# A change to a kernel

A Trainium2 kernel in raw Bass. Each change is traced through the code before it is run; then its result is given, and at the end why.

## The inputs

The reference program's inputs, by name, type and shape:

~~~text
x: float32 [8, 256, 1024]
itok_B_0_2: int32 [8]
condB_thresholds: float32 [8]
condB_deltas: float32 [8]
condB_zeropoints: float32 [8]
itok_B_3_7: int32 [8]
L0_cond_W: float32 [1024, 1024]
L0_cond_lora_A: float32 [5, 1024, 32]
L0_cond_lora_B_w: float32 [1024, 32]
L2_cond_weight: float32 [8, 1024, 1024]
L3_cond_A: float32 [8, 1024, 16]
L3_cond_B: float32 [8, 16, 1024]
~~~

## The kernel

This version passes the check below. Parts that the changes do not touch are left out, as marked.

~~~python
from contextlib import ExitStack
import concourse.bass as bass
import numpy as np
from concourse import mybir
ALU = mybir.AluOpType
ACT = mybir.ActivationFunctionType
F32 = mybir.dt.float32
F32R = mybir.dt.float32r
F8 = mybir.dt.float8e5
I8 = mybir.dt.int8
I32 = mybir.dt.int32
P = 128
B, S, D = 8, 256, 1024
T = D // P
BW = T * S
HW = BW // 2
CW = BW // 4
HALF = T // 2
QUAD = 32
R0 = 32
R3 = 16
G = 8
TOP_LEVEL = 63.0
ROUND = 12582912.0
# ... lines 25 to 31 stand in the diff
LAST_ORDER = (0, 3, 1, 2)
UNITS = ((0, 0, HW), (0, HW, HW)) + tuple((b, 0, BW) for b in range(1, B - 1))\
    + tuple((B - 1, first * S, (end - first) * S) for first, end in zip(PARTS, PARTS[1:]))
LAST = len(UNITS) - len(PARTS) + 1
# ... lines 36 to 42 stand in the diff
        def ps(name, shape):
            return ctx.enter_context(nc.psum_tensor(name, shape, F32))
        def sem(name):
# ... lines 46 to 52 stand in the diff
        x2 = sb("x2", [P, SLOTS, BW], F32)
        quant = sb("quant", [P, BW], F32)
        magnitude = sb("magnitude", [P, BW], F32)
        cand = sb("cand", [P, CANDS, BW], F32)
        mask = sb("mask", [P, MASKS, BW], F8)
        x3 = sb("x3", [P, BW], F32)
# ... lines 59 to 86 stand in the diff
        l2_ps = ps("l2_ps", [P, 2, CW])
        l3_ps = ps("l3_ps", [P, CW])
        bx_ps = ps("bx_ps", [P, CW])
        ids_loaded = sem("ids_loaded")
        params_loaded = sem("params_loaded")
        b0_loaded = sem("b0_loaded")
        w0_loaded = [sem(f"w0_loaded{o}") for o in range(T)]
        x_loaded = [sem(f"x_loaded{h}") for h in range(2)]
# ... lines 95 to 101 stand in the diff
        ident_zeroed = sem("ident_zeroed")
        ident_ready = sem("ident_ready")
        sums_zeroed = sem("sums_zeroed")
        sums_ready = sem("sums_ready")
        fold_ready = sem("fold_ready")
        param_step = sem("param_step")
# ... lines 108 to 110 left out
        w0_split_done = sem("w0_split_done")
        b0_hi_done = sem("b0_hi_done")
# ... lines 113 to 118 left out
        low_parts_done = sem("low_parts_done")
        low_sum_done = sem("low_sum_done")
# ... lines 121 to 130 left out
        x2_done = sem("x2_done")
        l2_done = sem("l2_done")
        x3_done = sem("x3_done")
        a3_hi_done = sem("a3_hi_done")
        a3_split_done = sem("a3_split_done")
        bx_done = sem("bx_done")
        bx_parts_done = sem("bx_parts_done")
        bx_sum_done = sem("bx_sum_done")
# ... lines 139 to 143 left out
        def units_of(b):
            return [u for u, unit in enumerate(UNITS) if unit[0] == b]
        def x2_count(b):
            return units_of(b)[-1] + 1
        def x2_unit(u):
            b, first, n = UNITS[u]
            return x2[:, b % SLOTS, first:first + n]
        def l2_bank(b, q):
            if b == B - 1:
                return l0_ps[:, q // 2, (q % 2) * CW:(q % 2 + 1) * CW]
            return l2_ps[:, q % 2, :]
        def l3_bank(b, q):
            if b == B - 1:
                return l0_ps[:, q // 2, (q % 2) * CW:(q % 2 + 1) * CW]
            return (l3_ps[:, :], l2_ps[:, 0, :], l2_ps[:, 1, :], bx_ps[:, :])[q]
# ... lines 159 to 169 stand in the diff
        def x_pieces(b, h):
            return 2 * b + h + 3
        def w0_pieces(n):
            return n + 2
        block = ctx.enter_context(nc.Block())
        @block.sync
        def _(sp):
            def load_x(b):
                for h in range(2):
                    cols = slice(h * HW, (h + 1) * HW)
                    sp.dma_start(x_raw[:, cols], x[b, :, cols]).then_inc(x_loaded[h], 16)
            def load_a0(b):
                label = sp.value_load(label_ids[0:1, b:b + 1], min_val=0, max_val=a0.shape[0] - 1)
# ... lines 183 to 216 stand in the diff
                    sp.wait_ge(x_split_done, x_pieces(b - 1, 1))
                else:
                    sp.wait_ge(x_added, 16 * (b - ADDED))
                sp.wait_ge(low_done, b)
                load_x(b)
                load_a0(b)
            def store(b, q):
                if b < B - 1:
                    sp.wait_ge(out_done, b * 4 + q + 1)
                elif q == 3:
                    sp.wait_ge(last_out_done, 1)
                else:
                    sp.wait_ge(out_done, b * 4 + q + 1)
                sp.dma_start(out[b, q], x3[:, q * CW:(q + 1) * CW]).then_inc(out_stored[q], 16)
            sp.dma_start(x_raw[:, 0:CW], x[0, :, 0:CW]).then_inc(x_quarter_loaded, 16)
            sp.dma_start(w0_stage(0)[:, 0:CW], w0[0, :, 0:CW]).then_inc(w0_half_loaded, 16)
            sp.dma_start(x_raw[:, CW:HW], x[0, :, CW:HW]).then_inc(x_loaded[0], 16)
            sp.dma_start(w0_stage(0)[:, CW:2 * CW], w0[0, :, CW:2 * CW]).then_inc(w0_loaded[0], 16)
            sp.dma_start(x_raw[:, HW:BW], x[0, :, HW:BW]).then_inc(x_loaded[1], 16)
            sp.dma_start(label_ids[:, :], labels.rearrange("(a n) -> a n", a=1)).then_inc(ids_loaded, 16)
            sp.dma_start(adapter_ids[:, :], adapters.rearrange("(a n) -> a n", a=1)).then_inc(ids_loaded, 16)
            for n in range(1, 5):
                load_w0(n)
# ... lines 240 to 246 stand in the diff
                  .then_inc(params_loaded, 16)
            load_w0(6)
# ... lines 249 to 273 stand in the diff
        def _(pool):
            pool.memset(ident[:, :], 0.0).then_inc(ident_zeroed, 1)
            pool.wait_ge(ident_zeroed, 1)
            pool.affine_select(out=ident[:, :], in_=ident[:, :], compare_op=ALU.not_equal, fill=1.0,
                               base=0, pattern=[[-1, P]], channel_multiplier=1).then_inc(ident_ready, 1)
            pool.memset(low_sum[:, :], 0.0).then_inc(sums_zeroed, 1)
            pool.memset(bx_sum[:, :], 0.0).then_inc(sums_zeroed, 1)
# ... lines 281 to 296 stand in the diff
                act.wait_ge(diag_added, n + 1)
                act.activation(w0_hi[:, ORDER[n], :], w0_stage(n), ACT.Copy).then_inc(w0_hi_done, 1)
            def split_first_w0(h):
# ... lines 300 to 304 left out
                act.activation(w0_hi[:, 0, cols], w0_stage(0)[:, cols], ACT.Copy).then_inc(w0_hi_done, 1)
            def split_first_x(h):
                cols = slice(h * CW, (h + 1) * CW)
                act.wait_ge((x_quarter_loaded, x_loaded[0], x_loaded[1], x_loaded[1])[h], 16)
                act.activation(x_hi[:, 0, cols], x_raw[:, cols], ACT.Copy).then_inc(x_hi_done, 1)
            def split_x(b, h):
                cols = slice(h * HW, (h + 1) * HW)
# ... lines 312 to 314 left out
                act.activation(x_hi[:, b % 2, cols], x_raw[:, cols], ACT.Copy).then_inc(x_hi_done, 1)
            def negate_x(b, h):
                cols = slice(h * HW, (h + 1) * HW)
                act.wait_ge(x_hi_done, x_pieces(b, h))
                act.activation(x_lo[:, b % 2, cols], x_hi[:, b % 2, cols].bitcast(F32), ACT.Copy, scale=-1.0)\
                   .then_inc(x_neg_done, 1)
            def split_batch(b):
                split_x(b, 0)
                split_x(b, 1)
                if b >= ADDED:
                    negate_x(b, 0)
# ... lines 326 to 334 stand in the diff
                    act.wait_ge(l0_done, 2 * (b - 1))
                act.activation(low_split[:, b % 2, :], bx_ps[:, S:2 * S], ACT.Copy).then_inc(low_hi_done, 1)
            def drain_l0(b, h):
                act.wait_ge(l0_done, 2 * b + h + 1)
                if b >= SLOTS:
                    act.wait_ge(x3_done, 4 * (b - SLOTS) + 4)
                act.activation(x2[:, b % SLOTS, h * HW:(h + 1) * HW], l0_ps[:, h, :], ACT.Copy).then_inc(x0_done, 1)
            def split_a3(b):
# ... lines 343 to 354 stand in the diff
                else:
                    act.wait_ge(bx_done, b + 1)
# ... lines 357 to 362 stand in the diff
                if u > 0:
                    act.wait_ge(merged, (u - 1) * G + 1)
                    act.wait_ge(masked, u * (G - 1))
                act.activation(magnitude[:, 0:n], x2_unit(u), ACT.Abs).then_inc(mag_done, 1)
            def candidate(u, j):
                b, first, n = UNITS[u]
                c = u * G + j
                k = G - 1 - j
                if j == 0:
# ... lines 372 to 377 stand in the diff
                n = UNITS[u][2]
                m = u * (G - 1) + j - 1
                k = G - 1 - j
                if m >= MASKS:
                    before, i = divmod(m - MASKS, G - 1)
                    act.wait_ge(merged, before * G + i + 2)
                act.activation(mask[:, m % MASKS, 0:n], magnitude[:, 0:n], ACT.Relu, bias=thr_bias[:, k:k + 1],
                               scale=STEEP, saturate=False).then_inc(masked, 1)
            def between(u, j):
                s = UNITS[u][0]
                if u == 0:
                    if j == 1:
                        split_batch(1)
# ... lines 391 to 393 left out
                    if j == 5:
                        split_x(2, 0)
                        low_rank_hi(1)
# ... lines 397 to 401 left out
                elif u == 1:
                    if j == 1:
                        drain_l0(1, 0)
                    if j == 4:
                        drain_l0(1, 1)
# ... lines 407 to 433 stand in the diff
                    if j == 6:
                        split_bx(s - 1)
            def quantise(u):
                candidate(u, 0)
                take_magnitude(u)
                candidate(u, 1)
# ... lines 440 to 450 stand in the diff
            split_first_x(2)
            split_first_x(3)
# ... lines 453 to 459 stand in the diff
            split_w0(6)
            split_w0(7)
            drain_l0(0, 0)
            act.wait_ge(param_step, 6)
            for u in range(len(UNITS)):
# ... lines 465 to 467 left out
            act.wait_ge(l3_done, 4 * (B - 1) + LAST_ORDER.index(3) + 1)
            act.activation(x3[:, 3 * CW:4 * CW], l3_bank(B - 1, 3), ACT.Copy).then_inc(last_out_done, 1)
        @block.vector
        def _(dve):
            def add_diag(n):
# ... lines 473 to 478 left out
                dve.tensor_tensor(d, d, ident[:, :], ALU.add).then_inc(diag_added, 1)
            def split_w0(n):
                o = ORDER[n]
                dve.wait_ge(w0_hi_done, w0_pieces(n))
                dve.tensor_tensor(w0_lo[:, o, :], w0_stage(n), w0_hi[:, o, :].bitcast(F32),
                                  ALU.subtract).then_inc(w0_split_done, 1)
            def split_first_w0(h):
                cols = slice(h * CW, (h + 1) * CW)
                dve.wait_ge(w0_hi_done, h + 1)
                dve.tensor_tensor(w0_lo[:, 0, cols], w0_stage(0)[:, cols], w0_hi[:, 0, cols].bitcast(F32),
                                  ALU.subtract).then_inc(w0_split_done, 1)
            def split_first_x(h):
                cols = slice(h * CW, (h + 1) * CW)
                dve.wait_ge(x_hi_done, h + 1)
                dve.tensor_tensor(x_lo[:, 0, cols], x_raw[:, cols], x_hi[:, 0, cols].bitcast(F32),
                                  ALU.subtract).then_inc(x_split_done, 1)
            def split_x(b, h):
                cols = slice(h * HW, (h + 1) * HW)
                dve.wait_ge(x_hi_done, x_pieces(b, h))
                dve.tensor_tensor(x_lo[:, b % 2, cols], x_raw[:, cols], x_hi[:, b % 2, cols].bitcast(F32),
                                  ALU.subtract).then_inc(x_split_done, 1)
            def low_rank_lo(b):
                rows = slice(3 * QUAD, 4 * QUAD)
                dve.wait_ge(low_hi_done, b + 1)
                dve.tensor_tensor(low_split[rows, b % 2, :], bx_ps[rows, S:2 * S], low_split[rows, b % 2, :].bitcast(F32),
# ... lines 504 to 525 stand in the diff
                k = G - 1 - j
                t = cand[:, c % CANDS, 0:n]
                dve.wait_ge(rounded, c + 1)
                dve.tensor_scalar(t, t, -ROUND, delta[:, k:k + 1], ALU.add, ALU.mult).then_inc(scaled, 1)
            def clip(u, j):
                n = UNITS[u][2]
                c = u * G + j
                k = G - 1 - j
                t = cand[:, c % CANDS, 0:n]
                dve.wait_ge(scaled, c + 1)
                dve.tensor_scalar(t, t, lower[:, k:k + 1], upper[:, k:k + 1], ALU.max, ALU.min).then_inc(clipped, 1)
            def merge(u, j):
                n = UNITS[u][2]
                c = u * G + j
                y = quant[:, 0:n]
                t = cand[:, c % CANDS, 0:n]
                dve.wait_ge(clipped, c + 1)
                if j == 0:
                    dve.wait_ge(mag_done, u + 1)
                    if u > 0:
                        dve.wait_ge(x2_done, u)
                    dve.scalar_tensor_tensor(y, magnitude[:, 0:n], sorted_thr[:, G - 1:G], t, ALU.is_gt, ALU.mult)\
                        .then_inc(merged, 1)
                else:
                    m = u * (G - 1) + j - 1
# ... lines 551 to 553 left out
            def between(u, j):
                s = UNITS[u][0]
# ... lines 556 to 561 left out
                elif u == 1:
                    if j == 5:
                        low_rank_lo(2)
                elif s < B - 1:
# ... lines 566 to 579 left out
                elif u == LAST:
# ... lines 581 to 584 left out
                elif u == LAST + 1:
# ... lines 586 to 590 left out
            def quantise(u):
                scale(u, 0)
                clip(u, 0)
                for j in range(G):
                    if j + 1 < G:
                        scale(u, j + 1)
                    merge(u, j)
                    if j + 1 < G:
                        clip(u, j + 1)
                    between(u, j)
                dve.wait_ge(merged, (u + 1) * G)
                dve.tensor_tensor(x2_unit(u), x2_unit(u), quant[:, 0:UNITS[u][2]], ALU.add).then_inc(x2_done, 1)
# ... lines 603 to 613 stand in the diff
            split_first_w0(0)
            split_first_x(1)
# ... lines 616 to 624 left out
            split_w0(3)
            split_w0(4)
# ... lines 627 to 644 stand in the diff
            split_w0(6)
            split_w0(7)
            dve.wait_ge(param_step, 6)
            dve.wait_ge(marks_ready, 2)
            for u in range(len(UNITS)):
# ... lines 650 to 657 left out
            for q in LAST_ORDER:
# ... lines 659 to 661 left out
        def _(pe):
            def main0(b, o):
                h = o // HALF
                dst = l0_ps[:, h, (o % HALF) * S:(o % HALF + 1) * S]
# ... lines 666 to 668 left out
                parts = ((0, 2), (2, 4), (4, 6), (6, 8)) if b == 0 and o == 0 else ((0, 4), (4, 8))
                for first, end in parts:
# ... lines 671 to 673 left out
                    elif b == 0:
                        pe.wait_ge(w0_hi_done, w0_pieces(n))
                    elif o == 0 and b < ADDED:
                        pe.wait_ge(x_split_done, x_pieces(b, first // HALF))
                    elif o == 0:
                        pe.wait_ge(x_added, 16 * (b - ADDED + 1))
                    for w, v in ((w0_hi, x_hi), (w0_hi, x_lo), (w0_lo, x_hi)):
                        if b == 0 and w is w0_lo:
                            pe.wait_ge(w0_split_done, w0_pieces(n) if o > 0 or first >= HALF else 1)
                        for k in range(first, end):
                            nc.tensor.matmul(dst, w[:, o, k * P:(k + 1) * P], v[:, b % 2, k * S:(k + 1) * S],
                                             start=(o % 2 == 0 and v is x_hi and w is w0_hi and k == 0), stop=False)
            def close0(b, o):
                h = o // HALF
                dst = l0_ps[:, h, (o % HALF) * S:(o % HALF + 1) * S]
# ... lines 689 to 692 left out
                last = nc.tensor.matmul(dst, b0_split[:, o * P:(o + 1) * P], low_split[:, b % 2, :], start=False,
                                        stop=(o % 2 == 1))
                if o in (HALF - 1, T - 1):
                    last.then_inc(l0_done, 1)
            def low_rank0(b, after):
# ... lines 698 to 704 left out
                for k in range(T):
                    rows = slice(k % 4 * QUAD, (k % 4 + 1) * QUAD)
                    last = nc.tensor.matmul(bx_ps[rows, 0:S], a0_raw[:, k, :], x_raw[:, k * S:(k + 1) * S],
                                            start=(k < 4), stop=(k >= 4))
                last.then_inc(low_done, 1)
# ... lines 710 to 716 stand in the diff
                o = ORDER[i]
                if i == 0 and 0 < b < 3:
# ... lines 719 to 722 left out
                else:
# ... lines 724 to 726 left out
                        sum_low(b)
                    if i == HALF - 1:
# ... lines 729 to 765 stand in the diff
                    pe.wait_ge(low_split_done, min(b + 4, B))
                    if b == B - 1:
                        pe.wait_ge(out_done, 4 * b)
                pe.wait_ge(x3_done, b * 4 + q + 1)
                n = 4 if b < B - 1 else 2
# ... lines 771 to 783 stand in the diff
                    pe.wait_ge(bx_split_done, b + 1)
                    pe.wait_ge(a3_split_done, b + 1)
                on_x3 = b == B - 1 and q == 3
                for i in range(2):
                    o = 2 * q + i
                    last = nc.tensor.matmul(l3_bank(b, q)[:, i * S:(i + 1) * S], a3_split[:, o * P:(o + 1) * P],
                                            bx_split[:, :], start=not on_x3, stop=not on_x3 or i == 1)
                last.then_inc(l3_done, 1)
            def layer3_pair(b, q):
                if q == 0:
                    pe.wait_ge(bx_split_done, b + 1)
                    pe.wait_ge(a3_split_done, b + 1)
                for i in range(2):
                    for side in range(2):
                        o = 2 * (q + side) + i
                        rows = slice(side * P // 2, (side + 1) * P // 2)
                        last = nc.tensor.matmul(l3_bank(b, q + side)[:, i * S:(i + 1) * S],
                                                a3_split[rows, o * P:(o + 1) * P], bx_split[rows, :],
                                                start=True, stop=True)
                        if i == 1:
                            last.then_inc(l3_done, 1)
            pe.wait_ge(ident_ready, 1)
            for i in range(WARM):
                nc.tensor.matmul(l3_ps[:, 0:P], ident[:, :], ident[:, :], start=True, stop=True)
# ... lines 808 to 840 left out
            for i in range(2):
                nc.tensor.matmul(l3_bank(B - 1, 3)[:, i * S:(i + 1) * S], ident[:, :],
                                 x3[:, (T - 2 + i) * S:(T - 1 + i) * S], start=(i == 0), stop=False)
            for q in LAST_ORDER:
                layer3(B - 1, q)
def kernel(x, itok_B_0_2, condB_thresholds, condB_deltas, condB_zeropoints, itok_B_3_7, L0_cond_W,
           L0_cond_lora_A, L0_cond_lora_B_w, L2_cond_weight, L3_cond_A, L3_cond_B):
    import concourse.bacc as bacc
    from concourse.bass_utils import run_bass_kernel_spmd
    def tiles_of_weights(w):
        w = np.asarray(w)
        lead = w.shape[:-2]
        n = len(lead)
        w = w.reshape(*lead, T, P, T, P)
# ... lines 855 to 861 stand in the diff
        "x": x.reshape(B, S, T, P).transpose(0, 3, 2, 1).reshape(B, P, BW),
        "labels": np.asarray(itok_B_0_2),
        "adapters": np.asarray(itok_B_3_7),
        "thresholds": np.asarray(condB_thresholds),
        "deltas": np.asarray(condB_deltas),
        "zeropoints": np.asarray(condB_zeropoints),
# ... lines 868 to 875 stand in the diff
    nc = bacc.Bacc("TRN2", target_bir_lowering=False, num_devices=1, dynamic_dma_scratch_size=1024)
    args = [nc.dram_tensor(name, a.shape, mybir.dt.from_np(a.dtype), kind="ExternalInput").ap()
            for name, a in arrays.items()]
    out = nc.dram_tensor("out", (B, 4, P, CW), F32, kind="ExternalOutput").ap()
    build(nc, *args, out)
    got = run_bass_kernel_spmd(nc, [arrays], core_ids=[0]).results[0]["out"]
    return np.ascontiguousarray(got.reshape(B, 4, P, 2, S).transpose(0, 4, 1, 3, 2)).reshape(B, S, D)
~~~

## The check

Each version is built for the chip and then run in the instruction-level simulator with its race detector on. The run must end, and the outputs must be finite and agree with the reference within bounds. A version can fail by a data race, a semaphore race, a deadlock, NaN or inf, wrong values, a read of memory that it has not written, or a refusal by the build. The simulator fills memory that was never written with NaN and refuses most reads of bytes that still belong to an earlier tile. The race detector takes semaphore waits and drains, with what follows from them, as order. Queue order serves between TensorE's matmuls and transposes, except in the row-tile case below; on another engine it does not order a compute instruction's write after an earlier compute instruction's read, whatever the distance. It also counts as data races, when nothing orders them, two engines on one PSUM bank and 32-partition quadrant, reads included; two matmuls from different row tiles of one tiling mode into one bank and quadrant; and two Pool instructions in which different Q7 cores both read or both write the same 16 partitions, the cores being counted from each operand's start partition. A wait on an engine's compute instruction covers its earlier compute instructions. Most reads of SBUF or PSUM bytes last written under another tensor's name are refused, padding included.

## Change 1, to the kernel above

~~~diff
--- before.py
+++ after.py
@@ -25,7 +25,13 @@
 CANDS = 3
 MASKS = 2
 SLOTS = 2
-CHUNKS = 3
+EDGE = 3
+SPLIT = B - 1
+EW = EDGE * P
+EX = EDGE * S
+RING = 5
+RAW = 3
+HALVES = 4
 STEEP = 2.0 ** 60
 PARTS = (0, 4, 6, 8)
 WARM = 14
@@ -36,7 +42,7 @@
 ORDER = (0, 2, 1, 3, 4, 6, 5, 7)
 AHEAD = (22, 29, 36, 43, 50, 57, 64, 64)
 ADDED = 2
-def build(nc, x, labels, adapters, thresholds, deltas, zeropoints, w0, a0, b0, w2, b3, a3, out):
+def build(nc, x, labels, adapters, thresholds, deltas, zeropoints, w0, a0, b0, w2, b3, b3_wide, a3, out):
     with ExitStack() as ctx:
         def sb(name, shape, dt):
             return ctx.enter_context(nc.sbuf_tensor(name, shape, dt))
@@ -46,7 +52,12 @@
             return ctx.enter_context(nc.semaphore(name))
         w0_hi = sb("w0_hi", [P, T, T * P], F32R)
         w0_lo = sb("w0_lo", [P, T, T * P], F32R)
-        w2_sb = sb("w2_sb", [P, CHUNKS, 2, T * P], F32)
+        w2_sb = sb("w2_sb", [P, RING, T * P - EW], F32)
+        w2_edge = sb("w2_edge", [P, RAW, EW], F32)
+        w2_hi = sb("w2_hi", [P, HALVES, EW], F32R)
+        w2_lo = sb("w2_lo", [P, HALVES, EW], F32R)
+        x2_hi = sb("x2_hi", [P, EX], F32R)
+        x2_lo = sb("x2_lo", [P, EX], F32R)
         x_raw = sb("x_raw", [P, BW], F32)
         x_hi = sb("x_hi", [P, 2, BW], F32R)
         x_lo = sb("x_lo", [P, 2, BW], F32R)
@@ -59,28 +70,24 @@
         a0_raw = sb("a0_raw", [P, T, R0], F32)
         b0_split = sb("b0_split", [P, D], F32R)
         low_split = sb("low_split", [P, 2, S], F32R)
-        low_parts = sb("low_parts", [P, S], F32)
-        b3_sb = sb("b3_sb", [P, T, 2 * QUAD], F32)
-        bx_parts = sb("bx_parts", [P, S], F32)
-        a3_raw = sb("a3_raw", [P, D], F32)
+        parts = sb("parts", [P, S], F32)
+        b3_sb = sb("b3_sb", [P, T * QUAD], F32)
         a3_split = sb("a3_split", [P, D], F32R)
         bx_split = sb("bx_split", [P, S], F32R)
         ident = sb("ident", [P, P], F32)
-        fold = sb("fold", [P, QUAD], F32)
         low_sum = sb("low_sum", [P, P], F32)
         bx_sum = sb("bx_sum", [P, P], F32)
-        table_warmup = sb("table_warmup", [P, 1], F32)
         thr = sb("thr", [P, G], F32)
         delta = sb("delta", [P, G], F32)
         zp = sb("zp", [P, G], F32)
         sorted_thr = sb("sorted_thr", [P, G], F32)
         thr_bias = sb("thr_bias", [P, G], F32)
         inv_delta = sb("inv_delta", [P, G], F32)
-        top = sb("top", [P, G], F32)
         lower = sb("lower", [P, G], F32)
         upper = sb("upper", [P, G], F32)
-        not_bx_hi = sb("not_bx_hi", [P, 1], F32)
-        not_a3_hi = sb("not_a3_hi", [P, 1], F32)
+        marks = sb("marks", [P, 2], F32)
+        not_bx_hi = marks[:, 0:1]
+        not_a3_hi = marks[:, 1:2]
         label_ids = sb("label_ids", [1, B], I32)
         adapter_ids = sb("adapter_ids", [1, B], I32)
         l0_ps = ps("l0_ps", [P, 2, HW])
@@ -95,7 +102,15 @@
         x_quarter_loaded = sem("x_quarter_loaded")
         w0_half_loaded = sem("w0_half_loaded")
         a0_loaded = sem("a0_loaded")
-        w2_loaded = [sem(f"w2_loaded{q}") for q in range(4)]
+        w2_loaded = [sem(f"w2_loaded{o}") for o in range(T)]
+        w2_edge_loaded = [sem(f"w2_edge_loaded{o}") for o in range(T)]
+        last_w2_loaded = [sem(f"last_w2_loaded{o}") for o in range(T)]
+        w2_used = sem("w2_used")
+        w2_hi_done = sem("w2_hi_done")
+        w2_neg_done = sem("w2_neg_done")
+        w2_added = [sem(f"w2_added{o}") for o in range(T)]
+        x2_hi_done = sem("x2_hi_done")
+        x2_split_done = sem("x2_split_done")
         b3_loaded = sem("b3_loaded")
         a3_loaded = sem("a3_loaded")
         out_stored = [sem(f"out_stored{q}") for q in range(4)]
@@ -159,11 +174,31 @@
         def bx_whole(b):
             return bx_ps[:, S:2 * S] if b < B - 1 else bx_ps[:, 0:S]
         def w0_stage(n):
-            return w2_sb[:, n // 2 % CHUNKS, n % 2, :]
+            return cand[:, (n // 2 + 1) % CANDS, n % 2 * T * P:(n % 2 + 1) * T * P]
         def w2_tile(b, o):
-            if b == B - 1 and o >= T - 2:
-                return x_raw[:, (o % 2) * T * P:(o % 2 + 1) * T * P]
-            return w2_sb[:, (4 * b + o // 2) % CHUNKS, o % 2, :]
+            if b == B - 1 and o >= RING:
+                return cand[:, o - RING, HW + EW:BW]
+            return w2_sb[:, (T * b + o) % RING, :]
+        def edge_tile(b, o):
+            if b == B - 1 and o >= RING:
+                return cand[:, o - RING, HW:HW + EW]
+            if b == B - 1:
+                return x_raw[:, o * EW:(o + 1) * EW]
+            return w2_edge[:, (T * b + o) % RAW, :]
+        def w2_block(b, o, k):
+            if k < EDGE:
+                return edge_tile(b, o)[:, k * P:(k + 1) * P]
+            return w2_tile(b, o)[:, (k - EDGE) * P:(k - EDGE + 1) * P]
+        def hi_tile(b, o):
+            return w2_hi[:, (T * b + o) % HALVES, :]
+        def lo_tile(b, o):
+            return w2_lo[:, (T * b + o) % HALVES, :]
+        def a3_raw(b):
+            return x3[:, HW:BW] if b < B - 1 else quant[:, HW:BW]
+        def b3_tile(b, k, w):
+            m = b3_sb[:, :] if b < B - 1 else magnitude[:, HW:HW + T * 2 * QUAD]
+            return m[:, k * w:(k + 1) * w]
+        fold = parts[:, 0:QUAD]
         def x0_halves(u):
             b, first, n = UNITS[u]
             return 2 * b + (first + n + HW - 1) // HW
@@ -183,34 +218,49 @@
                 sp.dma_start(a0_raw[:, :, :].rearrange("p k r -> p (k r)"),
                              a0[bass.ds(label, 1)].rearrange("l p w -> p (l w)")).then_inc(a0_loaded, 16)
             def load_w0(n):
-                if n >= 2 * CHUNKS:
-                    sp.wait_ge(w0_split_done, w0_pieces(n - 2 * CHUNKS))
+                if n >= 2 * CANDS:
+                    sp.wait_ge(w0_split_done, w0_pieces(n - 2 * CANDS))
                 sp.dma_start(w0_stage(n), w0[ORDER[n]]).then_inc(w0_loaded[n], 16)
             def adapter_of(b):
                 return sp.value_load(adapter_ids[0:1, b:b + 1], min_val=0, max_val=b3.shape[0] - 1)
-            def load_w2(b, q, adapter):
-                c = 4 * b + q
-                if b == B - 1 and q == 3:
+            def load_w2(b, o, adapter):
+                n = T * b + o
+                if b == B - 1 and o >= RING:
+                    sp.wait_ge(x2_done, LAST)
+                elif n >= RING:
+                    sp.wait_ge(w2_used, n - RING + 1)
+                sp.dma_start(w2_tile(b, o), w2[bass.ds(adapter, 1), o, :, EW:T * P].rearrange("l p w -> p (l w)"))\
+                  .then_inc(w2_loaded[o] if b < B - 1 else last_w2_loaded[o], 16)
+            def load_edge(b, o, adapter):
+                n = T * b + o
+                if b == B - 1 and o >= RING:
+                    sp.wait_ge(x2_done, LAST)
+                elif b == B - 1:
                     sp.wait_ge(x_added, 16 * (b - ADDED + 1))
                     sp.wait_ge(low_done, B)
-                    dst = x_raw[:, :]
-                else:
-                    if c < CHUNKS:
-                        sp.wait_ge(w0_split_done, w0_pieces((7, 3, 5)[q]))
-                    else:
-                        sp.wait_ge(l2_done, c - CHUNKS + 1)
-                    dst = w2_sb[:, c % CHUNKS, :, :].rearrange("p o w -> p (o w)")
-                sp.dma_start(dst, w2[bass.ds(adapter, 1), q].rearrange("l p o w -> p (l o) w")
-                             .rearrange("p o w -> p (o w)")).then_inc(w2_loaded[q], 16)
-            def load_adapter(b, adapter):
+                elif n >= RAW:
+                    sp.wait_ge(w2_added[(n - RAW) % T], 16 * ((n - RAW) // T + 1))
+                sp.dma_start(edge_tile(b, o), w2[bass.ds(adapter, 1), o, :, 0:EW].rearrange("l p w -> p (l w)"))\
+                  .then_inc(w2_edge_loaded[o] if b < B - 1 else last_w2_loaded[o], 16)
+            def load_b3(b, adapter):
+                if b < B - 1:
+                    if b > 0:
+                        sp.wait_ge(bx_done, b)
+                    dst, src = b3_sb[:, :], b3
+                else:
+                    sp.wait_ge(x2_done, LAST)
+                    dst, src = magnitude[:, HW:HW + T * 2 * QUAD], b3_wide
+                sp.dma_start(dst, src[bass.ds(adapter, 1)].rearrange("l p w -> p (l w)"))\
+                  .then_inc(b3_loaded, 16)
+            def load_a3(b, adapter):
                 if b == 0:
                     sp.wait_ge(b0_split_done, 1)
-                else:
-                    sp.wait_ge(bx_done, b)
-                    sp.wait_ge(a3_split_done, b)
-                sp.dma_start(b3_sb[:, :, :].rearrange("p k r -> p (k r)"),
-                             b3[bass.ds(adapter, 1)].rearrange("l p w -> p (l w)")).then_inc(b3_loaded, 16)
-                sp.dma_start(a3_raw[:, :], a3[bass.ds(adapter, 1)].rearrange("l r w -> r (l w)"))\
+                elif b < B - 1:
+                    sp.wait_ge(out_stored[2], 16 * b)
+                    sp.wait_ge(out_stored[3], 16 * b)
+                else:
+                    sp.wait_ge(x2_done, LAST)
+                sp.dma_start(a3_raw(b), a3[bass.ds(adapter, 1)].rearrange("l r w -> r (l w)"))\
                   .then_inc(a3_loaded, 16)
             def load_batch(b):
                 if b <= ADDED:
@@ -240,7 +290,7 @@
             sp.wait_ge(ids_loaded, 2 * 16)
             load_a0(0)
             for q in range(4):
-                sp.dma_start(a3_raw[q * QUAD:(q + 1) * QUAD, :], b0).then_inc(b0_loaded, 16)
+                sp.dma_start(a3_raw(0)[q * QUAD:(q + 1) * QUAD, :], b0).then_inc(b0_loaded, 16)
             load_w0(5)
             for dst, src in ((thr, thresholds), (delta, deltas), (zp, zeropoints)):
                 sp.dma_start(dst[:, :], src.rearrange("(a n) -> a n", a=1).to_broadcast([P, G]))\
@@ -249,25 +299,47 @@
             load_w0(7)
             load_batch(1)
             adapter = adapter_of(0)
-            for q in (1, 2, 0):
-                load_w2(0, q, adapter)
-            load_adapter(0, adapter)
+            for o in range(RING):
+                load_w2(0, o, adapter)
+                if o < RAW:
+                    load_edge(0, o, adapter)
+            load_b3(0, adapter)
+            load_a3(0, adapter)
             load_batch(2)
             load_batch(3)
-            for s in range(1, B + 1):
-                if s < B:
-                    load_w2(s - 1, 3, adapter)
-                if s < B:
-                    adapter = adapter_of(s)
-                    for q in range(3):
-                        load_w2(s, q, adapter)
-                        if q == 1 and s + 3 < B:
+            for o in range(RAW, T - 1):
+                load_edge(0, o, adapter)
+            for s in range(1, B):
+                for o in range(RING, T):
+                    load_w2(s - 1, o, adapter)
+                load_edge(s - 1, T - 1, adapter)
+                adapter = adapter_of(s)
+                if s < B - 1:
+                    for o in range(RING):
+                        load_w2(s, o, adapter)
+                        if o == 1 and s + 3 < B:
                             load_batch(s + 3)
-                    if s == B - 1:
-                        load_w2(s, 3, adapter)
-                    load_adapter(s, adapter)
-                for q in range(4) if s < B else LAST_ORDER:
+                        if o < RAW:
+                            load_edge(s, o, adapter)
+                    for o in range(RAW, T - 1):
+                        load_edge(s, o, adapter)
+                else:
+                    for o in range(RING):
+                        load_edge(s, o, adapter)
+                    load_w2(s, 0, adapter)
+                    for o in range(RING, T):
+                        load_w2(s, o, adapter)
+                        load_edge(s, o, adapter)
+                    load_a3(s, adapter)
+                    for o in range(1, RING):
+                        load_w2(s, o, adapter)
+                load_b3(s, adapter)
+                for q in range(4):
                     store(s - 1, q)
+                if s < B - 1:
+                    load_a3(s, adapter)
+            for q in LAST_ORDER:
+                store(B - 1, q)
             for q in range(4):
                 sp.wait_ge(out_stored[q], 16 * B)
         @block.gpsimd
@@ -281,16 +353,28 @@
             pool.wait_ge(sums_zeroed, 2)
             pool.wait_ge(fold_ready, 1)
             pool.tensor_copy(low_sum[:, 0:2 * QUAD].rearrange("p (q r) -> p q r", q=2),
-                             fold[:, :].unsqueeze(1).to_broadcast([P, 2, QUAD])).then_inc(sums_ready, 1)
-            pool.tensor_copy(low_sum[:, 3 * QUAD:4 * QUAD], fold[:, :]).then_inc(sums_ready, 1)
+                             fold.unsqueeze(1).to_broadcast([P, 2, QUAD])).then_inc(sums_ready, 1)
+            pool.tensor_copy(low_sum[:, 3 * QUAD:4 * QUAD], fold).then_inc(sums_ready, 1)
             for half in range(2):
                 pool.tensor_copy(bx_sum[:, half * P // 2:half * P // 2 + 3 * R3].rearrange("p (q r) -> p q r", q=3),
                                  fold[:, 0:R3].unsqueeze(1).to_broadcast([P, 3, R3])).then_inc(sums_ready, 1)
             def add_x(b):
                 pool.wait_ge(x_neg_done, 2 * (b - ADDED + 1))
                 pool.dma_start(x_lo[:, b % 2, :], x_raw[:, :], accum_op=ALU.add).then_inc(x_added, 16)
-            for b in range(ADDED, B):
-                add_x(b)
+            def add_w2(b, o):
+                pool.wait_ge(w2_neg_done, T * b + o + 1)
+                pool.dma_start(lo_tile(b, o), edge_tile(b, o), accum_op=ALU.add).then_inc(w2_added[o], 16)
+            add_x(2)
+            for o in range(HALVES):
+                add_w2(0, o)
+            for s in range(1, B):
+                if s + 2 < B:
+                    add_x(s + 2)
+                for o in range(HALVES, T):
+                    add_w2(s - 1, o)
+                if s < SPLIT:
+                    for o in range(HALVES):
+                        add_w2(s, o)
         @block.scalar
         def _(act):
             def split_w0(n):
@@ -326,9 +410,13 @@
                     negate_x(b, 1)
             def drain_low(b):
                 act.wait_ge(low_done, b + 1)
-                if b > 0:
+                if b == 0:
+                    act.wait_ge(sums_ready, 4)
+                else:
                     act.wait_ge(low_sum_done, b)
-                act.activation(low_parts[:, :], bx_ps[:, 0:S], ACT.Copy).then_inc(low_parts_done, 1)
+                if b > 3:
+                    act.wait_ge(bx_sum_done, b - 3)
+                act.activation(parts[:, :], bx_ps[:, 0:S], ACT.Copy).then_inc(low_parts_done, 1)
             def low_rank_hi(b):
                 act.wait_ge(low_sum_done, b + 1)
                 if b > 1:
@@ -343,12 +431,13 @@
                 act.wait_ge(a3_loaded, (b + 1) * 16)
                 if b > 0:
                     act.wait_ge(l3_done, 4 * b)
-                act.activation(a3_split[:, :], a3_raw[:, :], ACT.Copy).then_inc(a3_hi_done, 1)
+                act.activation(a3_split[:, :], a3_raw(b), ACT.Copy).then_inc(a3_hi_done, 1)
             def drain_bx(b):
                 act.wait_ge(bx_done, b + 1)
+                act.wait_ge(low_sum_done, min(b + 4, B))
                 if b > 0:
                     act.wait_ge(bx_sum_done, b)
-                act.activation(bx_parts[:, :], bx_ps[:, 0:S], ACT.Copy).then_inc(bx_parts_done, 1)
+                act.activation(parts[:, :], bx_ps[:, 0:S], ACT.Copy).then_inc(bx_parts_done, 1)
             def split_bx(b):
                 if b < B - 1:
                     act.wait_ge(bx_sum_done, b + 1)
@@ -357,6 +446,19 @@
                 if b > 0:
                     act.wait_ge(l3_done, 4 * b)
                 act.activation(bx_split[:, :], bx_whole(b), ACT.Copy).then_inc(bx_hi_done, 1)
+            def split_w2(b, o):
+                n = T * b + o
+                act.wait_ge(w2_edge_loaded[o], (b + 1) * 16)
+                if n >= HALVES:
+                    act.wait_ge(l2_done, n - HALVES + 1)
+                act.activation(hi_tile(b, o), edge_tile(b, o), ACT.Copy).then_inc(w2_hi_done, 1)
+                act.wait_ge(w2_hi_done, n + 1)
+                act.activation(lo_tile(b, o), hi_tile(b, o).bitcast(F32), ACT.Copy, scale=-1.0).then_inc(w2_neg_done, 1)
+            def split_x2(b):
+                act.wait_ge(x2_done, x2_count(b))
+                if b > 0:
+                    act.wait_ge(l2_done, T * b)
+                act.activation(x2_hi[:, :], x2[:, b % SLOTS, 0:EX], ACT.Copy).then_inc(x2_hi_done, 1)
             def take_magnitude(u):
                 b, first, n = UNITS[u]
                 act.wait_ge(x0_done, x0_halves(u))
@@ -372,6 +474,8 @@
                     act.wait_ge(x0_done, x0_halves(u))
                 if c >= CANDS:
                     act.wait_ge(merged, c - CANDS + 1)
+                elif c < 2:
+                    act.wait_ge(w0_split_done, w0_pieces(4 + 2 * c))
                 act.activation(cand[:, c % CANDS, 0:n], x2_unit(u), ACT.Identity, bias=ROUND,
                                scale=inv_delta[:, k:k + 1]).then_inc(rounded, 1)
             def test(u, j):
@@ -407,27 +511,45 @@
                         drain_low(2)
                     if j == 5:
                         low_rank_hi(2)
+                    if j >= 4:
+                        split_w2(0, j - 4)
                 elif s < B - 1:
-                    if j == 1 and s + 2 < B:
-                        split_batch(s + 2)
-                    if j == 3:
+                    if j == 1:
+                        split_x2(s - 1)
+                        if s + 2 < B:
+                            split_batch(s + 2)
+                    if j == 2:
+                        split_w2(s - 1, 4)
+                        split_w2(s - 1, 5)
                         split_a3(s - 1)
                         if s + 2 < B:
                             drain_low(s + 2)
-                    if j == 4 and s + 2 < B:
-                        low_rank_hi(s + 2)
+                    if j == 4:
+                        split_w2(s - 1, 7)
+                        if s + 2 < B:
+                            low_rank_hi(s + 2)
+                    if j == 5 and s < SPLIT:
+                        split_w2(s, 0)
+                        split_w2(s, 1)
                     if j == 6:
                         drain_l0(s + 1, 0)
+                        if s < SPLIT:
+                            split_w2(s, 2)
+                            split_w2(s, 3)
                     if j == 7:
                         drain_bx(s - 1)
                         split_bx(s - 1)
                         if s + 1 < B - 1:
                             drain_l0(s + 1, 1)
                 elif u == LAST:
+                    if j == 1:
+                        split_x2(s - 1)
                     if j == 2:
                         split_a3(s - 1)
                     if j == 3:
                         drain_l0(s, 1)
+                    if j >= 4:
+                        split_w2(s - 1, j)
                 elif u == LAST + 2:
                     if j == 5:
                         drain_bx(s - 1)
@@ -440,11 +562,13 @@
                 act.wait_ge(mag_done, u + 1)
                 for j in range(1, G):
                     test(u, j)
+                    if j == 4 and 0 < UNITS[u][0] < B - 1:
+                        split_w2(UNITS[u][0] - 1, 6)
                     if j + 1 < G:
                         candidate(u, j + 1)
                     between(u, j)
             act.wait_ge(ident_ready, 1)
-            act.activation(table_warmup[:, :], ident[:, 0:1], ACT.Abs)
+            act.activation(quant[:, 0:1], ident[:, 0:1], ACT.Abs)
             for h in range(2):
                 split_first_x(h)
                 split_first_w0(h)
@@ -453,7 +577,7 @@
             for n in range(1, 5):
                 split_w0(n)
             act.wait_ge(b0_loaded, 4 * 16)
-            act.activation(b0_split[:, :], a3_raw[:, :], ACT.Copy, scale=0.5).then_inc(b0_hi_done, 1)
+            act.activation(b0_split[:, :], a3_raw(0), ACT.Copy, scale=0.5).then_inc(b0_hi_done, 1)
             drain_low(0)
             split_w0(5)
             low_rank_hi(0)
@@ -504,22 +628,26 @@
                                   ALU.subtract).then_inc(low_split_done, 1)
             def split_a3(b):
                 dve.wait_ge(a3_hi_done, b + 1)
-                dve.scalar_tensor_tensor(a3_split[:, :], a3_split[:, :].bitcast(F32), not_a3_hi[:, 0:1], a3_raw[:, :],
+                dve.scalar_tensor_tensor(a3_split[:, :], a3_split[:, :].bitcast(F32), not_a3_hi, a3_raw(b),
                                          ALU.mult, ALU.add).then_inc(a3_split_done, 1)
             def split_bx(b):
                 dve.wait_ge(bx_hi_done, b + 1)
-                dve.scalar_tensor_tensor(bx_split[:, :], bx_split[:, :].bitcast(F32), not_bx_hi[:, 0:1], bx_whole(b),
+                dve.scalar_tensor_tensor(bx_split[:, :], bx_split[:, :].bitcast(F32), not_bx_hi, bx_whole(b),
                                          ALU.mult, ALU.add).then_inc(bx_split_done, 1)
             def drain_l2(b, q):
                 cols = slice(q * CW, (q + 1) * CW)
                 if b > 0:
                     dve.wait_ge(out_stored[q], 16 * b)
-                dve.wait_ge(l2_done, b * 4 + q + 1)
+                dve.wait_ge(l2_done, T * b + 2 * q + 2)
                 dve.tensor_tensor(x3[:, cols], l2_bank(b, q), x2[:, b % SLOTS, cols], ALU.add).then_inc(x3_done, 1)
             def finish(b, q):
                 cols = slice(q * CW, (q + 1) * CW)
                 dve.wait_ge(l3_done, b * 4 + (q if b < B - 1 else LAST_ORDER.index(q)) + 1)
                 dve.tensor_tensor(x3[:, cols], l3_bank(b, q), x3[:, cols], ALU.add).then_inc(out_done, 1)
+            def split_x2(b):
+                dve.wait_ge(x2_hi_done, b + 1)
+                dve.tensor_tensor(x2_lo[:, :], x2[:, b % SLOTS, 0:EX], x2_hi[:, :].bitcast(F32),
+                                  ALU.subtract).then_inc(x2_split_done, 1)
             def scale(u, j):
                 n = UNITS[u][2]
                 c = u * G + j
@@ -603,11 +731,13 @@
                 if 0 < UNITS[u][0] < B - 1:
                     for q in range(4):
                         finish(UNITS[u][0] - 1, q)
+                if UNITS[u][0] < SPLIT and u > 0:
+                    split_x2(UNITS[u][0])
             dve.wait_ge(ident_ready, 1)
             for mark, low in ((not_bx_hi, slice(QUAD, 2 * QUAD)), (not_a3_hi, slice(R3, 2 * R3))):
-                dve.tensor_reduce(mark[:, :], ident[:, :].rearrange("p (g c) -> p g c", g=2)[:, :, low],
+                dve.tensor_reduce(mark, ident[:, :].rearrange("p (g c) -> p g c", g=2)[:, :, low],
                                   mybir.AxisListType.XY, ALU.add, negate=True).then_inc(marks_ready, 1)
-            dve.tensor_reduce(fold[:, :], ident[:, :].rearrange("p (g r) -> p r g", g=4),
+            dve.tensor_reduce(fold, ident[:, :].rearrange("p (g r) -> p r g", g=4),
                               mybir.AxisListType.X, ALU.add).then_inc(fold_ready, 1)
             split_first_x(0)
             add_diag(0)
@@ -627,18 +757,18 @@
             add_diag(5)
             rows = slice(QUAD, 2 * QUAD)
             dve.wait_ge(b0_hi_done, 1)
-            dve.scalar_tensor_tensor(b0_split[rows, :], a3_raw[rows, :], 0.5,
+            dve.scalar_tensor_tensor(b0_split[rows, :], a3_raw(0)[rows, :], 0.5,
                                      b0_split[rows, :].bitcast(F32), ALU.mult, ALU.subtract).then_inc(b0_split_done, 1)
             dve.wait_ge(params_loaded, 3 * 16)
             dve.max(sorted_thr[:, :], thr[:, :]).then_inc(param_step, 1)
             dve.reciprocal(inv_delta[:, :], delta[:, :]).then_inc(param_step, 1)
-            dve.tensor_scalar(top[:, :], zp[:, :], -1.0, TOP_LEVEL, ALU.mult, ALU.add).then_inc(param_step, 1)
+            dve.tensor_scalar(upper[:, :], zp[:, :], -1.0, TOP_LEVEL, ALU.mult, ALU.add).then_inc(param_step, 1)
             dve.scalar_tensor_tensor(lower[:, :], zp[:, :], -1.0, delta[:, :], ALU.mult, ALU.mult)\
                 .then_inc(param_step, 1)
             add_diag(6)
             split_w0(5)
             dve.wait_ge(param_step, 3)
-            dve.tensor_tensor(upper[:, :], top[:, :], delta[:, :], ALU.mult).then_inc(param_step, 1)
+            dve.tensor_tensor(upper[:, :], upper[:, :], delta[:, :], ALU.mult).then_inc(param_step, 1)
             dve.tensor_scalar(thr_bias[:, :], sorted_thr[:, :], -STEEP, None, ALU.mult).then_inc(param_step, 1)
             low_rank_lo(0)
             add_diag(7)
@@ -710,7 +840,7 @@
             def sum_low(b):
                 pe.wait_ge(sums_ready, 4)
                 pe.wait_ge(low_parts_done, b + 1)
-                nc.tensor.matmul(bx_ps[:, S:2 * S], low_sum[:, :], low_parts[:, :], start=True, stop=True)\
+                nc.tensor.matmul(bx_ps[:, S:2 * S], low_sum[:, :], parts[:, :], start=True, stop=True)\
                   .then_inc(low_sum_done, 1)
             def tile0(n):
                 b, i = divmod(n, T)
@@ -729,37 +859,50 @@
                         for done in ORDER[:HALF]:
                             close0(b, done)
             def layer2(b, q):
-                pe.wait_ge(w2_loaded[q], (b + 1) * 16)
                 if q == 0:
                     pe.wait_ge(x2_done, x2_count(b))
                     if b > 0:
                         pe.wait_ge(out_done, 4 * b - 1)
-                else:
-                    if q > 1:
-                        pe.wait_ge(x3_done, b * 4 + q - 1)
+                elif q > 1:
+                    pe.wait_ge(x3_done, b * 4 + q - 1)
                 for i in range(2):
                     o = 2 * q + i
-                    for k in range(T):
-                        last = nc.tensor.matmul(l2_bank(b, q)[:, i * S:(i + 1) * S], w2_tile(b, o)[:, k * P:(k + 1) * P],
-                                                x2[:, b % SLOTS, k * S:(k + 1) * S], start=(k == 0), stop=(k == T - 1))
-                last.then_inc(l2_done, 1)
+                    pe.wait_ge(w2_loaded[o], (b + 1) * 16)
+                    for k in range(EDGE, T):
+                        last = nc.tensor.matmul(l2_bank(b, q)[:, i * S:(i + 1) * S], w2_block(b, o, k),
+                                                x2[:, b % SLOTS, k * S:(k + 1) * S], start=(i == 0 and k == EDGE),
+                                                stop=False)
+                    last.then_inc(w2_used, 1)
+                if q == 0:
+                    pe.wait_ge(x2_split_done, b + 1)
+                for i in range(2):
+                    o = 2 * q + i
+                    pe.wait_ge(w2_added[o], 16 * (b + 1))
+                    hi = hi_tile(b, o)
+                    lo = lo_tile(b, o)
+                    for w, v in ((hi, x2_hi), (hi, x2_lo), (lo, x2_hi)):
+                        for k in range(EDGE):
+                            last = nc.tensor.matmul(l2_bank(b, q)[:, i * S:(i + 1) * S], w[:, k * P:(k + 1) * P],
+                                                    v[:, k * S:(k + 1) * S], start=False,
+                                                    stop=(i == 1 and w is lo and k == EDGE - 1))
+                    last.then_inc(l2_done, 1)
             def last_layer2(part, quarters=range(4)):
                 b = B - 1
                 if part == 0:
                     pe.wait_ge(x0_done, 2 * B)
                 pe.wait_ge(x2_done, LAST + part + 1)
                 for q in quarters:
-                    if part == 0:
-                        pe.wait_ge(w2_loaded[q], (b + 1) * 16)
                     for i in range(2):
                         o = 2 * q + i
+                        if part == 0:
+                            pe.wait_ge(last_w2_loaded[o], 2 * 16)
                         for k in range(PARTS[part], PARTS[part + 1]):
                             last = nc.tensor.matmul(l2_bank(b, q)[:, i * S:(i + 1) * S],
-                                                    w2_tile(b, o)[:, k * P:(k + 1) * P],
+                                                    w2_block(b, o, k),
                                                     x2[:, b % SLOTS, k * S:(k + 1) * S],
                                                     start=(i == 0 and k == 0), stop=(i == 1 and k == T - 1))
                     if part == len(PARTS) - 2:
-                        last.then_inc(l2_done, 1)
+                        last.then_inc(l2_done, 2)
             def low_rank3(b, q):
                 if q == 0:
                     pe.wait_ge(b3_loaded, (b + 1) * 16)
@@ -771,13 +914,13 @@
                 w = P // n
                 for k in (2 * q, 2 * q + 1):
                     rows = slice(k % n * w, (k % n + 1) * w)
-                    last = nc.tensor.matmul(bx_ps[rows, 0:S], b3_sb[:, k, 0:w], x3[:, k * S:(k + 1) * S],
+                    last = nc.tensor.matmul(bx_ps[rows, 0:S], b3_tile(b, k, w), x3[:, k * S:(k + 1) * S],
                                             start=(k < n), stop=(k >= T - n))
                 if q == 3:
                     last.then_inc(bx_done, 1)
             def sum_bx(b):
                 pe.wait_ge(bx_parts_done, b + 1)
-                nc.tensor.matmul(bx_ps[:, S:2 * S], bx_sum[:, :], bx_parts[:, :], start=True, stop=True)\
+                nc.tensor.matmul(bx_ps[:, S:2 * S], bx_sum[:, :], parts[:, :], start=True, stop=True)\
                   .then_inc(bx_sum_done, 1)
             def layer3(b, q):
                 if q == 0:
@@ -855,7 +998,7 @@
         return np.ascontiguousarray(w.transpose(*range(n), n, n + 3, n + 2, n + 1)).reshape(*lead, T, P, T * P)
     x = np.asarray(x)
     b3 = np.asarray(L3_cond_B).reshape(-1, R3, T, P).transpose(0, 3, 2, 1)
-    b3 = np.concatenate([b3] * 3 + [np.zeros_like(b3)], axis=3)
+    b3_wide = np.concatenate([b3] * 3 + [np.zeros_like(b3)], axis=3)
     a3 = np.asarray(L3_cond_A).transpose(0, 2, 1)
     a3 = np.concatenate(([a3] * 3 + [np.zeros_like(a3)]) * 2, axis=1)
     arrays = {
@@ -868,8 +1011,9 @@
         "w0": tiles_of_weights(L0_cond_W),
         "a0": np.asarray(L0_cond_lora_A).reshape(-1, T, P, R0).transpose(0, 2, 1, 3).reshape(-1, P, T * R0),
         "b0": np.asarray(L0_cond_lora_B_w).T,
-        "w2": tiles_of_weights(L2_cond_weight).reshape(-1, 4, 2, P, T * P).transpose(0, 1, 3, 2, 4),
-        "b3": b3.reshape(-1, P, T * 2 * QUAD),
+        "w2": tiles_of_weights(L2_cond_weight),
+        "b3": b3_wide[:, :, :, 0:QUAD].reshape(-1, P, T * QUAD),
+        "b3_wide": b3_wide.reshape(-1, P, T * 2 * QUAD),
         "a3": a3,
     }
     arrays = {name: np.ascontiguousarray(a) for name, a in arrays.items()}
~~~

### Trace

1. Hunks in order.
- Constants: `CHUNKS` goes; `EDGE`=3, `SPLIT`=7, `EW`=384, `EX`=768, `RING`=5, `RAW`=3, `HALVES`=4.
- SBUF: `w2_sb` becomes [P,5,640]; new `w2_edge`, `w2_hi`, `w2_lo`, `x2_hi`, `x2_lo`; `parts` replaces `low_parts`, `bx_parts`, `fold`; `a3_raw`, `top`, `table_warmup` go; `marks` is new.
- Semaphores: per-tile `w2_loaded`, `w2_edge_loaded`, `last_w2_loaded`, `w2_added`; counters `w2_used`, `w2_hi_done`, `w2_neg_done`, `x2_hi_done`, `x2_split_done`.
- Views: `w0_stage` into `cand`; `a3_raw(b)` into `x3` or `quant`; last-batch tiles into `cand`, `x_raw`, `magnitude`.
- SP: `load_w2`, `load_edge`, `load_b3`, `load_a3`, new order.
- Pool: `add_w2`, interleaved with `add_x`.
- ACT: waits in `drain_low`, `drain_bx`, `candidate`; `split_w2`, `split_x2`; warm-up writes `quant[:, 0:1]`.
- DVE: `split_x2`; `drain_l2` counts; `upper` in place.
- PE: `layer2` rewritten, `l2_done` per tile; `last_layer2` increments 2.
- Host: `w2` per tile, `b3`, `b3_wide`.

2. Space per partition, in bytes. Removed: `w2_sb` 24576, two parts 2048, `b3_sb` 2048, `a3_raw` 4096, `fold` 128, small tensors about 44: about 32940. Added: 12800+4608+6144+6144+3072+3072+1024+1024+8 = 37896. Growth is about 4950. Total after: `w0_hi`/`w0_lo` 65536, new w2 and x2 splits 35840, `x_raw` 8192, `x_hi`/`x_lo` 32768, `x2` 16384, `quant`/`magnitude` 16384, `cand` 24576, `mask` 4096, `x3` 8192, `a0_raw` 1024, `b0_split` 4096, `low_split` 2048, `parts` 1024, `b3_sb` 1024, `a3_split` 4096, `bx_split` 1024, `ident`/`low_sum`/`bx_sum` 1536: 227840. Seven [P,8] tensors 224, `marks` 8, ids 64: 228136. With scratch 1024: 229160. The Trainium skill page "SBUF — State Buffer" gives 224 KiB = 229376 active bytes. It fits with 216 bytes spare; alignment padding is not visible in the code.

3. Units. `UNITS` has 2+6+3 = 11 entries; `LAST` = 11−4+1 = 8; u=8,9,10 are batch 7 with n = 1024, 512, 512. `x2_done >= 8` means unit 7 is added, so every use of the upper halves of `cand`, `quant`, `magnitude` has ended, through the `merged` chain. Units 8 to 10 touch columns 0:1024 at most, and the last-batch loads land at `HW` and above. These aliases are disjoint.

4. `w0_stage` in `cand`. n=0,1 → slot 1; 2,3 → slot 2; 4,5 → slot 0; 6,7 → slot 1 again, guarded by `w0_split_done >= w0_pieces(n-6)`. Unit 0 writes columns 0:1024, the even stages. c=0 (slot 0, stage 4) waits 6 = `w0_pieces(4)`; c=1 (slot 1, stage 6) waits 8; c=2 (slot 2, stage 2, piece 4) follows those waits on ACT. The odd halves are first written in unit 2, after `merged` waits on DVE instructions that follow `split_w0(7)`. The stages are all consumed before overwrite.

5. `parts`. `fold` is read by four Pool copies; `drain_low(0)` waits `sums_ready >= 4` before overwriting. `drain_low(s+2)` at unit s waits `bx_sum_done >= s-1`, i.e. `sum_bx(s-2)`, fed by `drain_bx(s-2)` at j=7 of the previous unit. `drain_bx(b)` waits `low_sum_done >= b+4`, `sum_low(b+3)`, fed at j=2 of the same unit. Both readers are covered.

6. `layer2` PSUM flags. One `start` at i=0, k=3. The Trainium skill page "PSUM — Partial Sum Buffer" says that flag clears the written bits of the whole bank, so i=1's first matmul overwrites columns 256:512 and the edge matmuls add. k=3..7 plus k=0..2 in three products covers all eight blocks. `l2_done` reaches 8b+2q+2 after quarter q, matching `drain_l2`; the last batch gives 56+2 per quarter, matching 58..64.

7. hi/lo ring. `split_w2(b,o)` waits `l2_done >= n-3`, the edge matmuls of tile n−4, the previous user of slot n%4. `add_w2` waits `w2_neg_done >= n+1`; PE waits `w2_added[o]`. `load_edge` waits `w2_added` of tile n−3, which follows ACT's read of the same slot. ACT order is n=0..3 in unit 1 (j=4..7), then per unit 4,5 (j=2), 6 (after `test` at j=4), 7, next 0,1, next 2,3; at u=8, 4..7. Counts ascend. Accumulating DMA sits on Pool, as the Trainium skill page "DMA: Bandwidth & Descriptors" requires; the float32r destination casts, also a Pool feature.

8. `split_x2` on DVE. It is added after the `finish` loop of the unit: `if UNITS[u][0] < SPLIT and u > 0: split_x2(UNITS[u][0])`. At u=1 DVE waits `x2_hi_done >= 1`. ACT issues `split_x2(0)` in `between(2, 1)`. Before that ACT runs `candidate(2,0)` (c=16, `merged >= 14`), `take_magnitude(2)` (`merged >= 9`), `candidate(2,1)` (15), `test(2,1)` (m=14, before=1, i=5, `merged >= 15`), `candidate(2,2)` (16). All are met by unit 1's merges. `x0_done` for batch 1 comes from `drain_l0(1,·)` in unit 1. No cycle here.

9. SP against ACT at the start. After `load_batch(3)`, `load_edge(0,3)` waits `w2_added[0]`. Does `load_batch(3)` block it? It waits `x_added >= 16`, fed by batch 2's split in unit 0, and `low_done >= 3`, fed by PE's `low_rank0` for batch 2. `split_w2(0,3)` at j=7 then needs edge 3, loaded after `w2_added[0]` from j=4. It resolves. In unit 2, `split_batch(3)` has x loaded; `split_w2(0,4)` needs `l2_done >= 1`, needing `x2_split_done >= 1` and `w2_added[0]`, both available.

10. Middle trip, s=1. Pool: `add_x(3)` follows ACT j=1, then tiles 4..7. SP: `load_w2(0,5..7)` need `w2_used` 1..3; `load_edge(0,7)` needs `w2_added[4]`. `load_batch(4)` needs `x_added >= 32`, `low_done >= 4`. Edges (1,0..2) need `w2_added[5..7]`. SP then blocks in `load_edge(1,4)`: n=12 needs tile 9 added (j=5), `load_edge(1,6)` needs tile 11 (j=6, after `drain_l0(2,0)`). Then `load_b3(1)` waits `bx_done >= 1`, stores of batch 0, `load_a3(1)`. `split_w2(1,3)` needs `l2_done >= 8`. `drain_l0(2,0)` needs `x3_done >= 4` from DVE `drain_l2` placements, which are left out, as is the PE order.

11. `a3_raw` in `x3[:, HW:BW]`. Load waits `out_stored[2]`, `[3]` of batch b−1. It is then overwritten by `drain_l2(b, 2)` and `(b, 3)` on DVE, which wait `out_stored` and `l2_done` only. The readers are ACT `split_a3(b)` and DVE `split_a3(b)`. ACT's `split_a3` at j=2 precedes `split_w2(b,6)`, whose `w2_neg_done` covers it, giving `l2_done >= 8b+7`: q=3 is covered for ACT. q=2 needs tile 5, whose `split_w2` precedes `split_a3` on ACT; coverage there can come from DVE `split_a3` earlier on DVE. Even then DVE's own read of `x3[:, 1024:2048]` is followed by DVE's write with only queue order, which the detector rejects, unless a DVE wait covers it. `clip` waits `scaled` and `merge` waits `clipped`, both DVE counters; a `scale` issued after `split_a3` and awaited before `drain_l2(b,2)` covers the read. The placements in DVE `between` are left out.

12. Last batch. `x_raw` edges span 5·384 = 1920 ≤ 2048, after `x_added` and `low_done >= 8`. `last_w2_loaded[o]` gets two DMAs, awaited at 32. `magnitude[1024:1536]` holds 8·64 columns. `split_a3(6)` at u=8, j=2, precedes all `split_w2(6,4..7)`. The warm-up write to `quant[:, 0:1]` is covered by `mag_done` before `merge(0,0)`. `upper` waits `param_step >= 3` before its in-place update.

13. Weighing. No printed line gives a certain fault. The riskiest access is `drain_l2(b,2)` overwriting `a3_raw(b)`; it is closed if `dve.wait_ge(a3_hi_done, b + 1)` and a `dve.wait_ge(scaled, c + 1)` precede it, which ACT's move of `split_a3` to j=2 suits. Next ranks the 216-byte space margin, then a cycle through the unseen PE order. The forecast is a pass.

Verdict before the run: it passes the check (chance of passing: 57 in 100).

### Result

The version passed the check.

## Why change 1 passed

A near version failed with a semaphore race:

~~~text
SemaphoreRace: Pool (I-1242) increments semaphore 135:w2_added from 16 to 32 and is not ordered after SP (I-6388)'s wait for it >= 16, which can be met by Pool (I-1240) (incremented it to 16) and also by this update: on hardware the wait may pass after either.
~~~

From that version to this one (the hunks that bear on the fault; 2 others are left out):

~~~diff
--- before.py
+++ after.py
@@ -105,8 +105,9 @@
         w2_loaded = [sem(f"w2_loaded{o}") for o in range(T)]
         w2_edge_loaded = [sem(f"w2_edge_loaded{o}") for o in range(T)]
+        last_w2_loaded = [sem(f"last_w2_loaded{o}") for o in range(T)]
         w2_used = sem("w2_used")
         w2_hi_done = sem("w2_hi_done")
         w2_neg_done = sem("w2_neg_done")
-        w2_added = sem("w2_added")
+        w2_added = [sem(f"w2_added{o}") for o in range(T)]
         x2_hi_done = sem("x2_hi_done")
         x2_split_done = sem("x2_split_done")
@@ -239,7 +240,7 @@
                     sp.wait_ge(low_done, B)
                 elif n >= RAW:
-                    sp.wait_ge(w2_added, 16 * (n - RAW + 1))
+                    sp.wait_ge(w2_added[(n - RAW) % T], 16 * ((n - RAW) // T + 1))
                 sp.dma_start(edge_tile(b, o), w2[bass.ds(adapter, 1), o, :, 0:EW].rearrange("l p w -> p (l w)"))\
-                  .then_inc(w2_edge_loaded[o], 16)
+                  .then_inc(w2_edge_loaded[o] if b < B - 1 else last_w2_loaded[o], 16)
             def load_b3(b, adapter):
                 if b < B - 1:
@@ -363,5 +364,5 @@
             def add_w2(b, o):
                 pool.wait_ge(w2_neg_done, T * b + o + 1)
-                pool.dma_start(lo_tile(b, o), edge_tile(b, o), accum_op=ALU.add).then_inc(w2_added, 16)
+                pool.dma_start(lo_tile(b, o), edge_tile(b, o), accum_op=ALU.add).then_inc(w2_added[o], 16)
             add_x(2)
             for o in range(HALVES):
@@ -877,5 +878,5 @@
                 for i in range(2):
                     o = 2 * q + i
-                    pe.wait_ge(w2_added, 16 * (T * b + o + 1))
+                    pe.wait_ge(w2_added[o], 16 * (b + 1))
                     hi = hi_tile(b, o)
                     lo = lo_tile(b, o)
~~~

The most fragile place is the completion count of the accumulating DMAs in `add_w2`, several of which can be in flight together. The Trainium skill page "DMA: Bandwidth & Descriptors" gives the rule: when two DMAs in flight share a semaphore, a wait for 16 can be filled by the later DMA's engines before the earlier one has landed.

The near version declared one `w2_added = sem("w2_added")` and `load_edge` waited `16 * (n - RAW + 1)`, which is 16 at n=3. Pool's `add_w2(0, 1)` waits only on `w2_neg_done`, so nothing orders it after that wait or after the increment of `add_w2(0, 0)` that the wait counts. The message matches: I-1240 (likely `add_w2(0, 0)`) and I-1242 (likely `add_w2(0, 1)`) can both meet SP's wait I-6388. Edge slot 0 could then be reloaded while the add still reads it.

The passing version has `w2_added = [sem(f"w2_added{o}") for o in range(T)]` and waits on `w2_added[(n - RAW) % T]`. The next increment of one semaphore comes from tile n+8. Its `split_w2` needs `load_edge` of n+8, which SP issues after the wait in `load_edge` of n+3, and needs `l2_done >= n+5`, which follows PE's `pe.wait_ge(w2_added[o], 16 * (b + 1))`. Both waits have a single possible source. On the chip: not run.

The trace in hindsight. Step 7 came closest: it followed the `w2_added` waits for data order, but never asked whether two DMAs could meet one wait, the risk the near version exposes.

Step 2 miscounts the small tensors: `thr`, `delta`, `zp`, `sorted_thr`, `thr_bias`, `inv_delta`, `lower` and `upper` are eight [P,8] tensors, 256 bytes and not 224. The total is therefore 228168, or 229192 with the scratch, and the margin is at most 184 bytes, not the 216 that steps 2 and 13 give; that it fits still stands.

Steps 9, 10 and 11 rested on left-out lines: the PE order and DVE's `between`. The pass settles that the tensors fit and, for the simulator only, the absence of a cycle and the order of `drain_l2(b, 2)` after the reads of `a3_raw(b)`.

To carry over. When a change adds a stream of DMAs that can overlap, check each completion wait for a second DMA that could fill the same count. Give each in-flight tile its own semaphore, and find the line that orders that semaphore's next increment after every wait on it that does not count it, or after the increments which that wait counts.
